# A change to a kernel

A Trainium2 kernel in Tile for eight cores. Each change is traced through the code before it is run; then its result is given, and at the end why.

## The inputs

From the reference program:

~~~python
kernel_name = 'mk_adaln_d1_jaxref_r8_c57417'
~~~

The reference program's inputs, by name, type and shape, before any split over the cores:

~~~text
L0_attn_x: bfloat16 [4, 512, 256]
L0_attn_wq_codes: bfloat16 [256, 2048]
L0_attn_wq_scales: bfloat16 [8, 2048]
L0_attn_bq: bfloat16 [2048]
L0_attn_wk_codes: bfloat16 [256, 2048]
L0_attn_wk_scales: bfloat16 [8, 2048]
L0_attn_bk: bfloat16 [2048]
L0_attn_wv_codes: bfloat16 [256, 2048]
L0_attn_wv_scales: bfloat16 [8, 2048]
L0_attn_bv: bfloat16 [2048]
L0_attn_wo_codes: bfloat16 [2048, 256]
L0_attn_wo_scales: bfloat16 [64, 256]
L0_attn_bo: bfloat16 [256]
L0_ffn_W: bfloat16 [256, 256]
L0_ffn_gate_w: bfloat16 [8, 256]
L0_ffn_A: bfloat16 [8, 16, 256]
L0_ffn_B: bfloat16 [8, 256, 16]
L0_c: bfloat16 [4, 256]
L0_wmod: bfloat16 [256, 1536]
~~~

## The kernel

This version passes the check below. Parts that the changes do not touch are left out, as marked.

~~~python
import concourse.bass as bass
import concourse.tile as tile
from concourse import mybir
from concourse.libnrt import (
    PhysicalAddress,
    get_dma_mask_from_physical,
    logical_to_physical_core_id,
)
F32 = mybir.dt.float32
F16 = mybir.dt.float16
BF = mybir.dt.bfloat16
ALU = mybir.AluOpType
ACTF = mybir.ActivationFunctionType
AX = mybir.AxisListType.X
POOL = mybir.EngineType.Pool
SCALE = 1.0 / float(128.0**0.5)
HPB = ("core_a", "core_b")
def input_shard_spec():
    cols = (None, "hbm")
    return {
        "L0_attn_x": (HPB, None, None),
        "L0_attn_wq_codes": cols,
# ... lines 23 to 33 left out
    }
def _peer(arm, rank):
    logical = arm.logical - arm.logical % 8 + rank
    phys = logical_to_physical_core_id(logical, arm.node_id_4, trn_type="TRN2")
    mask = get_dma_mask_from_physical(int(arm) % 128, phys)
    return PhysicalAddress.from_phys(phys, node_id=arm.node_id_4), mask
def _mask(arm, src, dst):
    base = arm.logical - arm.logical % 8
    ids = [logical_to_physical_core_id(base + r, arm.node_id_4, trn_type="TRN2") for r in (src, dst)]
    return get_dma_mask_from_physical(ids[0] % 128, ids[1])
def kernel(tc: tile.TileContext, ins: dict, outs: list) -> None:
# ... lines 45 to 47 left out
    with (
        tc.tile_pool(name="const", bufs=1) as cp,
        tc.tile_pool(name="work", bufs=2) as wp,
        tc.tile_pool(name="ps_s", bufs=3, space=bass.MemoryType.PSUM) as ps_s,
        tc.tile_pool(name="ps_t", bufs=2, space=bass.MemoryType.PSUM) as ps_t,
        tc.tile_pool(name="ps_o", bufs=1, space=bass.MemoryType.PSUM) as ps_o,
        tc.tile_pool(name="ps_ot", bufs=1, space=bass.MemoryType.PSUM) as ps_ot,
        tc.tile_pool(name="ps_y", bufs=1, space=bass.MemoryType.PSUM) as ps_y,
    ):
        ENG = mybir.EngineType
        x_sb = cp.tile([128, 4, 256], BF, name="x_sb")
        cc_ = cp.tile([128, 2], BF, name="cc_")
        c01 = cp.tile([128, 4], F32, name="c01")
        wma = cp.tile([128, 2, 512], BF, name="wma")
        wmb = cp.tile([128, 2, 1024], BF, name="wmb")
# ... lines 63 to 66 left out
        for n in ("k", "q", "v"):
            codes[n] = cp.tile([128, 2, 1024], BF, name=f"codes_{n}")
            scb[n] = cp.tile([128, 1024], BF, name=f"scb_{n}")
            w16[n] = cp.tile([128, 2, 1024], F16, name=f"w16_{n}")
        def load_w(eng, n, f0, f1):
            cs = slice(f0 * 512, f1 * 512)
            eng.dma_start(
                out=codes[n][:, :, cs], in_=g[f"w{n}_codes"].rearrange("(p j) n -> p j n", j=2)[:, :, cs]
            )
            eng.dma_start(
                out=scb[n][:, cs],
                in_=g[f"w{n}_scales"][:, cs].unsqueeze(1).broadcast_to([8, 16, (f1 - f0) * 512]),
            )
        def dequant(eng, n, f):
            cs = slice(f * 512, f * 512 + 512)
            eng.tensor_tensor(
                w16[n][:, :, cs], codes[n][:, :, cs],
                scb[n][:, cs].unsqueeze(1).broadcast_to([128, 2, 512]), op=ALU.mult,
            )
        def mod_cols(wm, first, name, step):
            pm = ps_y.tile([128, 256], F32, name="pm", tag="y")
# ... lines 88 to 98 left out
            t = cp.tile([128, 4], F32, name=name)
            nc.vector.tensor_tensor(t[:], pm[:, 0:4], c01[:], op=ALU.add)
            return t
        def stats(src, name):
            n = src.shape[1]
            st = wp.tile([128, n, 6], F32, name=f"st_{name}")
            mv = wp.tile([128, n, 2], F32, name=f"mv_{name}")
            for t in range(n):
                nc.vector.bn_stats(st[:, t], src[:, t])
            for t in range(n):
                nc.vector.bn_aggr(mv[:, t], st[:, t])
            rs = wp.tile([128, n], F32, name=f"rs_{name}")
            nc.scalar.activation(rs[:], mv[:, :, 1], ACTF.Ln, bias=eps[:], scale=1.0)
            nc.scalar.activation(rs[:], rs[:], ACTF.Exp, scale=-0.5)
            return mv, rs
        ones16 = cp.tile([128, 128], F16, name="ones16")
        eps = cp.tile([128, 1], F32, name="eps")
        zer = cp.tile([128, 512], F16, name="zer")
        ident = cp.tile([128, 128], F16, name="ident")
        identb = cp.tile([128, 128], BF, name="identb")
        en = cp.tile([128, 2], F32, name="en")
        silu = cp.tile([128, 2], F16, name="silu")
        xn = cp.tile([128, 4, 256], F16, name="xn")
        hT = cp.tile([128, 2, 512], F16, name="hT")
        V = cp.tile([128, 4, 8, 129], F16, name="V")
        codes_o = cp.tile([128, 8, 256], BF, name="codes_o")
        sco = cp.tile([128, 8, 256], BF, name="sco")
        x_own = cp.tile([128, 2, 256], BF, name="x_own")
        bo_b = cp.tile([128, 256], BF, name="bo_b")
        rows = cp.tile([24, 128], BF, name="rows")
        fw = cp.tile([128, 2, 256], BF, name="fw")
        fa = cp.tile([128, 256], BF, name="fa")
        fg = cp.tile([8, 256], BF, name="fg")
        fb = cp.tile([128, 2, 8, 16], BF, name="fb")
        cols = cp.tile([128, 24], F32, name="cols")
        bqs = cp.tile([128, 8], F32, name="bqs")
        bvc = cp.tile([128, 8], F16, name="bvc")
        with tc.manual_schedule():
# ... lines 137 to 152 left out
            for b in range(4):
                nc.sync.dma_start(
                    out=sco[b * 32 : b * 32 + 32], in_=scv[b].unsqueeze(0).broadcast_to([32, 8, 256])
                )
            nc.sync.dma_start(out=fw[:], in_=g["ffn_W"].rearrange("(j p) n -> p j n", p=128))
# ... lines 158 to 166 left out
            nc.gpsimd.affine_select(
                out=ident[:], in_=ones16[:], compare_op=ALU.is_equal, fill=0.0, base=0,
                pattern=[[-1, 128]], channel_multiplier=1,
            )
# ... lines 171 to 174 left out
            par_v = nc.vector.snap(nc.vector.partition_id() % 2)
            nc.gpsimd.memset(c01[:, 0:2], 0.0)
            nc.gpsimd.memset(c01[:, 2:4], 1.0)
            wps = ps_o.tile([128, 512], F32, name="wps", tag="o")
            def warm(n, w=512):
                for _ in range(n):
                    nc.tensor.matmul(
                        wps[:, 0:w], lhsT=ones16[:], rhs=zer[:, 0:w], start=True, stop=True
                    )
            warm(9)
            nc.vector.tensor_copy(identb[:], ident[:])
            mvs, rss_ = [], []
            for hf in range(2):
                mv = cp.tile([128, 2, 2], F32, name=f"mv1_{hf}")
                st = cp.tile([128, 2, 6], F32, name=f"st1_{hf}")
                rs = cp.tile([128, 2], F32, name=f"rs1_{hf}")
# ... lines 191 to 194 left out
                if hf == 0:
                    nc.gpsimd.tensor_scalar(en[:], cc_[:], -1.0, 80.0, op0=ALU.mult, op1=ALU.min)
                    nc.scalar.activation(en[:], en[:], ACTF.Exp)
                    nc.gpsimd.tensor_scalar(en[:], en[:], 1.0, None, op0=ALU.add)
                nc.scalar.activation(rs[:], mv[:, :, 1], ACTF.Ln, bias=eps[:], scale=1.0)
                nc.scalar.activation(rs[:], rs[:], ACTF.Exp, scale=-0.5)
                mvs.append(mv)
                rss_.append(rs)
            nb = cp.tile([128, 2], F32, name="nb")
            def norm_v(t):
                mv, rs = mvs[t // 2], rss_[t // 2]
                nc.vector.tensor_scalar(
                    xn[:, t], x_sb[:, t], mv[:, t % 2, 0:1], rs[:, t % 2 : t % 2 + 1],
                    op0=ALU.subtract, op1=ALU.mult,
                )
            def norm_a(t):
                mv, rs = mvs[t // 2], rss_[t // 2]
                b = nb[:, t // 2 : t // 2 + 1]
                nc.vector.scalar_tensor_tensor(
                    b, mv[:, 1, 0:1], -1.0, rs[:, 1:2], op0=ALU.mult, op1=ALU.mult
                )
                nc.scalar.activation(xn[:, t], x_sb[:, t], ACTF.Identity, bias=b, scale=rs[:, 1:2])
# ... lines 217 to 222 left out
            ph = [ps_t.tile([128, 512], F16, name=f"ph{j}", tag="pt") for j in range(2)]
            def tr(t):
                for j in range(2):
                    nc.tensor.transpose(
                        ph[j][:, t * 128 : (t + 1) * 128], xn[:, t, j::2], ident[:]
                    )
            tr(0)
# ... lines 230 to 236 left out
            for hf in range(2):
                dst = slice(hf * 256, hf * 256 + 256)
                off_v, off_a = ((p * 256 if hf else (1 - p) * 256) for p in (par_v, par_a))
                nc.vector.tensor_scalar(
                    hT[:, 0, dst], ph[0][:, bass.ds(off_v, 256)],
                    moda[:, 2:3], moda[:, 0:1], op0=ALU.mult, op1=ALU.add,
                )
                nc.scalar.activation(
                    hT[:, 1, dst], ph[1][:, bass.ds(off_a, 256)], ACTF.Identity,
                    bias=moda[:, 1:2], scale=moda[:, 3:4],
                )
            pr = ps_ot.tile([128, 1024], BF, name="pr", tag="ot")
            nc.tensor.transpose(pr[:, 0:24], rows[:], identb[0:24, 0:24])
            warm(3)
            nc.vector.tensor_copy(cols[:], pr[:, 0:24])
            nc.vector.tensor_scalar(bqs[:], cols[:, 8:16], SCALE, None, op0=ALU.mult)
            dequant(nc.vector, "q", 0)
            dequant(nc.vector, "v", 0)
# ... lines 255 to 258 left out
            nc.gpsimd.dma_start(
                out=x_own[:],
                in_=g["x"][0, bass.ds(par_g * 256, 256), :].rearrange("(t p) d -> p t d", p=128),
            )
            nc.gpsimd.dma_start(out=bo_b[:], in_=g["bo"][None, :].broadcast_to([128, 256]))
            nc.gpsimd.dma_start(out=fg[:], in_=g["ffn_gate_w"][:, :])
            nc.gpsimd.memset(V[:, :, :, 128:129], 1.0)
        mb = cp.tile([128, 4, 2], F32, name="mb")
        modb = mb[:].rearrange("p a b -> p (a b)")[:, 2:6]
        ga16 = cp.tile([128, 256], F16, name="ga16")
        wos = cp.tile([128, 8, 256], F16, name="wos")
        wo16 = cp.tile([128, 8, 256], F16, name="wo16")
        brow = cp.tile([128, 256], F16, name="brow")
        gbo = cp.tile([128, 256], F16, name="gbo")
        fws = cp.tile([128, 2, 256], F16, name="fws")
        fas = cp.tile([128, 256], F16, name="fas")
        fgs = cp.tile([8, 256], F16, name="fgs")
        fbs = cp.tile([128, 2, 128], F16, name="fbs")
        wallc = cp.tile([128, 2, 392], F16, name="wallc")
        sbh = cp.tile([128, 4], F16, name="sbh")
        sbw = cp.tile([128, 392], F32, name="sbw")
        mnw = cp.tile([128, 392], F32, name="mnw")
        wall = cp.tile([128, 2, 520], F16, name="wall")
        def mod_b():
            pm = ps_y.tile([128, 256], F32, name="pmb", tag="y")
            for m in range(8):
                for j in range(2):
                    nc.tensor.matmul(
                        pm[:, m : m + 1], lhsT=wmb[:, j, m * 128 : m * 128 + 128],
                        rhs=silu[:, j : j + 1], start=(j == 0), stop=(j == 1),
                    )
            nc.vector.tensor_copy(mb[:], pm[:, 0:8].rearrange("p (a b) -> p a b", b=2))
            nc.vector.tensor_scalar(mb[:, 2], mb[:, 2], 1.0, None, op0=ALU.add)
            gg = mb[:, 0::3]
            g2 = cp.tile([128, 2, 2], F32, name="g2")
            sg = cp.tile([128, 2, 2], F32, name="sg")
            nc.vector.tensor_scalar(sg[:], gg, 0.0, 0.5, op0=ALU.is_ge, op1=ALU.subtract)
            nc.vector.tensor_scalar(g2[:], gg, 2.0, None, op0=ALU.mult)
            nc.vector.scalar_tensor_tensor(g2[:], g2[:], -1.0, g2[:], op0=ALU.mult, op1=ALU.max)
            nc.vector.scalar_tensor_tensor(gg, g2[:], 0.5, sg[:], op0=ALU.max, op1=ALU.mult)
            dg = cp.tile([128, 2, 128], F16, name="dg")
            for j in range(2):
                nc.vector.tensor_scalar(dg[:, j], ident[:], mb[:, 0, j : j + 1], None, op0=ALU.mult)
            return dg
        def mod_c(dg):
            pg = ps_y.tile([128, 256], F32, name="pg", tag="y")
            nc.tensor.matmul(
                pg[:], lhsT=ones16[:], rhs=dg[:].rearrange("p a b -> p (a b)"), start=True, stop=True
            )
            nc.scalar.activation(ga16[:], pg[:], ACTF.Copy)
        def ffn_prep():
            for j in range(2):
                nc.gpsimd.tensor_scalar(
                    fws[:, j], fw[:, j], mb[:, 3, j : j + 1], 1.0, op0=ALU.mult, op1=ALU.mult
                )
                nc.gpsimd.tensor_scalar(
                    fbs[:, j], fb[:, j].rearrange("p e r -> p (e r)"), mb[:, 3, j : j + 1], 16.0,
                    op0=ALU.mult, op1=ALU.mult,
                )
            nc.gpsimd.tensor_copy(fas[:], fa[:])
            nc.gpsimd.tensor_copy(fgs[:], fg[:])
            nc.gpsimd.tensor_copy(sbh[:], modb)
        def ffn_rows(k):
            p = ps_s.tile([128, 392], F32, name="psb", tag="s")
            for j in range(2):
                c = 2 * k + j
                nc.tensor.matmul(
                    p[:], lhsT=sbh[:, c : c + 1].broadcast_to([128, 128]), rhs=wall[:, j, 0:392],
                    start=(j == 0), stop=(j == 1),
                )
            if k:
                nc.scalar.activation(mnw[:], p[:], ACTF.Copy, scale=1.0 / 256)
            else:
                nc.scalar.activation(sbw[:], p[:], ACTF.Copy)
        def ffn_centre(j):
            t = wp.tile([128, 392], F32, name="wsc")
            nc.gpsimd.tensor_scalar(
                t[:], wall[:, j, 0:392], modb[:, 2 + j : 3 + j], 1.0, op0=ALU.mult, op1=ALU.mult
            )
            nc.gpsimd.tensor_tensor(wallc[:, j], t[:], mnw[:], op=ALU.subtract)
        def wo_first(q):
            sl = slice(2 * q, 2 * q + 2)
            nc.gpsimd.tensor_tensor(wos[:, sl], codes_o[:, sl], sco[:, sl], op=ALU.mult)
        def wo_second(q):
            sl = slice(2 * q, 2 * q + 2)
            nc.gpsimd.tensor_tensor(
                wo16[:, sl], wos[:, sl], ga16[:].unsqueeze(1).broadcast_to([128, 2, 256]),
                op=ALU.mult,
            )
        def bias_row():
            pb = ps_s.tile([128, 512], F32, name="pb", tag="s")
            for h in range(8):
                nc.tensor.matmul(
                    pb[:, 0:256], lhsT=bvc[:, h : h + 1].broadcast_to([128, 128]), rhs=wo16[:, h],
                    start=(h == 0), stop=False,
                )
            nc.tensor.matmul(pb[:, 0:256], lhsT=ident[:], rhs=gbo[:], start=False, stop=True)
            nc.scalar.activation(brow[:], pb[:, 0:256], ACTF.Copy)
        def ffn_weights(j):
            pf = ps_s.tile([128, 520], F16, name="pf", tag="s")
            cs = slice(j * 128, (j + 1) * 128)
            for o_ in range(2):
                nc.tensor.transpose(pf[:, o_ * 128 : (o_ + 1) * 128], fws[:, o_, cs], ident[:])
            nc.tensor.transpose(pf[:, 256:264], fgs[:, cs], ident[0:8, 0:8])
            nc.tensor.transpose(pf[:, 264:392], fas[:, cs], ident[:])
            nc.tensor.transpose(pf[:, 392:520], fbs[:, j], ident[:])
            nc.vector.tensor_copy(wall[:, j], pf[:])
        KT = cp.tile([128, 8, 512], F16, name="KT")
        QT = cp.tile([128, 8, 512], F16, name="QT")
        def proj(n, h):
            if True:
                p = ps_s.tile([128, 512], F32, name="pkq", tag="s")
                for j in range(2):
                    nc.tensor.matmul(
                        p[:], lhsT=w16[n][:, j, h * 128 : (h + 1) * 128], rhs=hT[:, j],
                        start=(j == 0), stop=(j == 1),
                    )
                if n == "k":
                    nc.scalar.activation(
                        KT[:, h], p[:], ACTF.Identity, bias=cols[:, h : h + 1], scale=1.0
                    )
                elif h < 4:
                    nc.vector.tensor_scalar(
                        QT[:, h], p[:], SCALE, bqs[:, h : h + 1], op0=ALU.mult, op1=ALU.add
                    )
                else:
                    nc.scalar.activation(
                        QT[:, h], p[:], ACTF.Identity, bias=bqs[:, h : h + 1], scale=SCALE
                    )
        def proj_v(f, t):
            p = ps_t.tile([128, 512], F32, name="pv", tag="pt")
            for j in range(2):
                nc.tensor.matmul(
                    p[:], lhsT=hT[:, j, t * 128 : (t + 1) * 128],
                    rhs=w16["v"][:, j, f * 512 : (f + 1) * 512], start=(j == 0), stop=(j == 1),
                )
            dst = V[:, t, f * 4 : f * 4 + 4, 0:128]
            src = p[:].rearrange("p (h d) -> p h d", d=128)
            if (f, t) in ((0, 1), (1, 1), (1, 2), (1, 3)):
                nc.scalar.activation(dst, src, ACTF.Copy)
            else:
                nc.vector.tensor_copy(dst, src)
        U = {}
        units = [(qt, hp) for qt in (0, 2, 1, 3) for hp in range(4)]
        nu = len(units)
        def st_a(u, heads=(0, 1)):
            qt, hp = u
            d = U.setdefault(u, {})
            if heads[0] == 0:
                d["pexp"] = wp.tile([128, 2, 512], F16, name="pexp", bufs=3)
                d["nm"] = wp.tile([128, 2], F32, name="nm", bufs=4)
            nm = d["nm"]
            for i in heads:
                h = hp * 2 + i
                s = ps_s.tile([128, 512], F32, name="s", tag="s")
                nc.tensor.matmul(
                    s[:], lhsT=QT[:, h, qt * 128 : (qt + 1) * 128], rhs=KT[:, h], start=True, stop=True
                )
                nc.vector.tensor_reduce(nm[:, i : i + 1], s[:], AX, ALU.max, negate=True)
                nc.scalar.activation(
                    d["pexp"][:, i], s[:], ACTF.Exp, bias=nm[:, i : i + 1], scale=1.0
                )
        def st_b(u):
            d = U[u]
            pt = ps_t.tile([128, 2, 512], F16, name="pt", tag="pt")
            for i in range(2):
                for j in range(4):
                    nc.tensor.transpose(
                        pt[:, i, j * 128 : (j + 1) * 128], d["pexp"][:, i, j * 128 : (j + 1) * 128], ident[:]
                    )
            d["ptsb"] = wp.tile([128, 2, 512], F16, name="ptsb", bufs=3)
            nc.vector.tensor_copy(d["ptsb"][:], pt[:])
        def st_c(u):
            qt, hp = u
            d = U[u]
            pool, tag = (ps_s, "s") if u == units[-2] else (ps_o, "o")
            o = d["o"] = pool.tile([128, 2, 129], F32, name="o", tag=tag)
            for i in range(2):
                h = hp * 2 + i
                for j in range(4):
                    nc.tensor.matmul(
                        o[:, i], lhsT=d["ptsb"][:, i, j * 128 : (j + 1) * 128], rhs=V[:, j, h],
                        start=(j == 0), stop=(j == 3),
                    )
            rc = d["rc"] = wp.tile([128, 2, 1], F32, name="rc", bufs=4)
            nc.vector.reciprocal(rc[:], o[:, :, 128:129])
            d["on"] = wp.tile([128, 2, 128], F16, name="on", bufs=3)
            if u in (units[0], units[-3]):
                nc.vector.tensor_tensor(
                    d["on"][:], o[:, :, 0:128], rc[:].broadcast_to([128, 2, 128]), op=ALU.mult
                )
        def st_n(u):
            d = U[u]
            if u != units[0]:
                for i in range(2):
                    nc.scalar.activation(
                        d["on"][:, i], d["o"][:, i, 0:128], ACTF.Copy, scale=d["rc"][:, i]
                    )
        L = {}
        def last_b(i):
            d = U[units[-1]]
            pt = ps_t.tile([128, 512], F16, name="ptl", tag="pt")
            for j in range(4):
                nc.tensor.transpose(
                    pt[:, j * 128 : (j + 1) * 128], d["pexp"][:, i, j * 128 : (j + 1) * 128], ident[:]
                )
            t = L["p", i] = wp.tile([128, 512], F16, name=f"ptl{i}")
            nc.vector.tensor_copy(t[:], pt[:])
        def last_c():
            d = U[units[-1]]
            o = ps_s.tile([128, 2, 129], F32, name="ol", tag="s")
            for i in range(2):
                for j in range(4):
                    nc.tensor.matmul(
                        o[:, i], lhsT=L["p", i][:, j * 128 : (j + 1) * 128], rhs=V[:, j, 6 + i],
                        start=(j == 0), stop=(j == 3),
                    )
            rc = wp.tile([128, 2, 1], F32, name="rcl")
            nc.vector.reciprocal(rc[:], o[:, :, 128:129])
            d["on"] = wp.tile([128, 2, 128], F16, name="on", bufs=3)
            nc.vector.tensor_tensor(
                d["on"][:], o[:, :, 0:128], rc[:].broadcast_to([128, 2, 128]), op=ALU.mult
            )
        def st_t(u):
            d = U[u]
            pool, tag = (ps_t, "pt") if u == units[-1] else (ps_ot, "ot")
            ot = d["ot"] = pool.tile([128, 2, 128], F16, name="ot", tag=tag)
            for i in range(2):
                nc.tensor.transpose(ot[:, i], d["on"][:, i], ident[:])
        def st_e(u):
            d = U[u]
            d["osb"] = wp.tile([128, 2, 128], F16, name="osb", bufs=3)
            if u == units[-1]:
                nc.vector.tensor_copy(d["osb"][:], d["ot"][:])
            else:
                nc.scalar.activation(d["osb"][:], d["ot"][:], ACTF.Copy)
        Y = {}
        xob = cp.tile([128, 2, 256], F16, name="xob")
        def st_y(u):
            qt, hp = u
            d = U.pop(u)
            if hp == 0 and qt < 3:
                Y[qt] = ps_y.tile([128, 256], F32, name="y", tag="y")
            if hp == 0 and qt == 3:
                Y[3] = [
                    ps_y.tile([128, 128], F32, name="y3a", tag="y"),
                    ps_s.tile([128, 128], F32, name="y3b", tag="s"),
                ]
            def mm(lhsT, rhs, start, stop):
                if qt < 3:
                    nc.tensor.matmul(Y[qt][:], lhsT=lhsT, rhs=rhs, start=start, stop=stop)
                else:
                    for c in range(2):
                        nc.tensor.matmul(
                            Y[3][c][:], lhsT=lhsT, rhs=rhs[:, c * 128 : (c + 1) * 128],
                            start=start, stop=stop,
                        )
            for i in range(2):
                osb = d["osb"][:, i]
                mm(osb, wo16[:, hp * 2 + i], hp == 0 and i == 0, qt == 3 and hp == 3 and i == 1)
            if qt < 2 and hp == 3:
                mm(ident[:], brow[:], False, True)
            if qt == 2 and hp == 3:
                mm(ident[:], xob[:, 0], False, False)
                mm(ident[:], recv[:, 0], False, True)
            if qt == 3 and hp == 1:
                mm(ident[:], xob[:, 1], False, False)
            if qt == 3 and hp == 2:
                mm(ident[:], recv[:, 1], False, False)
        ysend = cp.tile([128, 2, 256], F16, name="ysend")
        recv = cp.tile([128, 2, 256], F16, name="recv")
        F = {0: {}, 1: {}}
        def f_stats(t):
            d = F[t]
            mv = d["mv"] = wp.tile([128, 2], F32, name="mv2")
            if t == 0:
                st = wp.tile([128, 6], F32, name="st2")
                nc.vector.bn_stats(st[:], d["x2"][:])
            else:
                st = wp.tile([128, 2, 6], F32, name="st3")
                x2h = d["x2h"] = wp.tile([128, 256], F16, name="x2h")
                nc.vector.bn_stats(st[:, 1], Y[3][1][:])
                nc.scalar.activation(x2h[:, 0:128], Y[3][0][:], ACTF.Copy)
                nc.vector.bn_stats(st[:, 0], Y[3][0][:])
                nc.scalar.activation(x2h[:, 128:256], Y[3][1][:], ACTF.Copy)
            nc.vector.bn_aggr(mv[:], st[:])
        def f_rstd(t):
            d = F[t]
            rs = d["rs"] = wp.tile([128, 1], F32, name="rs2")
            nc.scalar.activation(rs[:], d["mv"][:, 1:2], ACTF.Ln, bias=eps[:], scale=1.0)
            nc.scalar.activation(rs[:], rs[:], ACTF.Exp, scale=-0.5)
        def f_copy(t):
            d = F[t]
            x2 = d["x2"] = wp.tile([128, 256], F32, name="x2")
            if t == 0:
                nc.scalar.activation(x2[:], Y[2][:], ACTF.Copy)
            else:
                for c in range(2):
                    nc.scalar.activation(x2[:, c * 128 : (c + 1) * 128], Y[3][c][:], ACTF.Copy)
        def f_half(t):
            d = F[t]
            d["x2h"] = wp.tile([128, 256], F16, name="x2h")
            nc.gpsimd.tensor_copy(d["x2h"][:], d["x2"][:])
        def f_x2s(t):
            d = F[t]
            d["x2s"] = wp.tile([128, 256], F32, name="x2s")
            nc.gpsimd.tensor_tensor(d["x2s"][:], d["x2"][:], sbw[:, 0:256], op=ALU.add)
        def f_mm0(t):
            d = F[t]
            f = ps_s.tile([128, 392], F32, name="f0", tag="s")
            for j in range(2):
                nc.tensor.matmul(f[:], lhsT=d["xT"][:, j], rhs=wallc[:, j], start=(j == 0), stop=(j == 1))
            fs = wp.tile([128, 392], F32, name="fs")
            nc.scalar.activation(fs[:], f[:], ACTF.Copy, scale=d["rs"][:])
            nc.gpsimd.tensor_tensor(fs[:, 256:392], fs[:, 256:392], sbw[:, 256:392], op=ALU.add)
            d["lg"], d["hA"] = fs[:, 256:264], fs[:, 264:392]
            pre = wp.tile([128, 256], F32, name="pre")
            nc.gpsimd.tensor_tensor(pre[:], fs[:, 0:256], d["x2s"][:], op=ALU.add)
            d["pre"] = pre
        def f_tr(t):
            d = F[t]
            p2 = d["p2"] = ps_t.tile([128, 2, 128], F16, name="p2", tag="pt")
            for j in range(2):
                nc.tensor.transpose(p2[:, j], d["x2h"][:, j * 128 : (j + 1) * 128], ident[:])
        def f_xT(t):
            d = F[t]
            d["xT"] = wp.tile([128, 2, 128], F16, name="xT")
            if t == 0:
                nc.scalar.activation(d["xT"][:], d["p2"][:], ACTF.Copy)
            else:
                nc.vector.tensor_copy(d["xT"][:], d["p2"][:])
        def f_mm(t):
            d = F[t]
            xT = d["xT"]
            f = d["f"] = ps_s.tile([128, 512], F32, name="f", tag="s")
            f1 = ps_s.tile([128, 256], F32, name="f1", tag="s")
# ... lines 595 to 603 left out
        def f_lg(t):
            d = F[t]
            if t == 1:
                lg = wp.tile([128, 8], F32, name="lg")
                nc.vector.scalar_tensor_tensor(
                    lg[:], d["f"][:, 0:8], d["rs"][:], sbw[:, 256:264], op0=ALU.mult, op1=ALU.add
                )
                d["lg"] = lg[:]
            lg = d["lg"]
            nm1 = wp.tile([128, 1], F32, name="nm1")
            nc.vector.tensor_reduce(nm1[:], lg, AX, ALU.max, negate=True)
            ex = d["ex"] = wp.tile([128, 8], F32, name="ex")
            nc.scalar.activation(ex[:], lg, ACTF.Exp, bias=nm1[:], scale=1.0)
            m8 = d["m8"] = wp.tile([128, 8], F32, name="m8")
            nc.vector.max(m8[:], lg)
        def f_hA(t):
            d = F[t]
            hA = wp.tile([128, 128], F16, name="hA")
            d["hA"] = hA[:]
            nc.vector.scalar_tensor_tensor(
                hA[:], d["f"][:, 8:136], d["rs"][:], sbw[:, 264:392], op0=ALU.mult, op1=ALU.add
            )
        def f_pre(t):
            d = F[t]
            p0 = wp.tile([128, 256], F32, name="p0")
            nc.scalar.activation(p0[:], d["f1"], ACTF.Copy, scale=d["rs"][:])
            pre = d["pre"] = wp.tile([128, 256], F32, name="pre")
            nc.gpsimd.tensor_tensor(pre[:], p0[:], d["x2s"][:], op=ALU.add)
        def f_hw(t):
            d = F[t]
            em = wp.tile([128, 8], F32, name="em")
            ss = d["ss"] = wp.tile([128, 1], F32, name="ss")
            nc.vector.scalar_tensor_tensor(
                em[:], d["lg"], d["m8"][:, 1:2], d["ex"][:], op0=ALU.is_ge, op1=ALU.mult,
                accum_out=ss[:],
            )
            hw = wp.tile([128, 8, 16], F16, name="hw")
            nc.vector.tensor_tensor(
                hw[:], d["hA"].rearrange("p (e r) -> p e r", r=16),
                em[:].unsqueeze(2).broadcast_to([128, 8, 16]), op=ALU.mult,
            )
            d["hw"] = hw
        def f_p3(t):
            d = F[t]
            p3 = d["p3"] = ps_t.tile([128, 128], F16, name="p3", tag="pt")
            nc.tensor.transpose(p3[:], d["hw"][:].rearrange("p e r -> p (e r)"), ident[:])
        def f_hwT(t):
            d = F[t]
            rss = d["rss"] = wp.tile([128, 1], F32, name="rss")
            hwT = d["hwT"] = wp.tile([128, 128], F16, name="hwT")
            if t == 0:
                nc.scalar.activation(hwT[:], d["p3"][:], ACTF.Copy)
            else:
                nc.vector.tensor_copy(hwT[:], d["p3"][:])
            nc.vector.reciprocal(rss[:], d["ss"][:])
        def f_phw(t):
            d = F[t]
            ph_ = d["ph"] = ps_s.tile([128, 512], F32, name="phw", tag="s")
            nc.tensor.matmul(ph_[:, 0:256], lhsT=d["hwT"][:], rhs=wall[:, :, 392:520], start=True, stop=True)
        def f_x3(t):
            d = F[t]
            x3 = d["x3"] = cp.tile([128, 256], BF, name=f"x3_{t}")
            nc.vector.scalar_tensor_tensor(
                x3[:], d["ph"][:, 0:256], d["rss"][:], d["pre"][:], op0=ALU.mult, op1=ALU.add
            )
        def warm_tail():
            w = ps_o.tile([128, 512], F32, name="wt", tag="o")
            for _ in range(18):
                nc.tensor.matmul(w[:, 0:128], lhsT=ones16[:], rhs=zer[:, 0:128], start=True, stop=True)
        gath = cp.tile([128, 2, 8, 256], BF, name="gath")
        with tc.collective(
            replica_groups=[list(range(8))], shared_outs=[recv[:], gath[:]], sems=4
        ) as cc:
            def gather(t):
                sem = cc.sems[2 + t]
                x3 = F[t]["x3"]
                for arm in tc.SwitchCoreId([POOL]):
                    rank = arm.logical % 8
                    if rank == 0:
                        nc.gpsimd.tensor_copy(gath[:, t, 0], x3[:])
                        total = sum(bin(_mask(arm, r, 0)).count("1") for r in range(1, 8))
                        cc.wait_inc(sem, total, acquire=[gath[:, t]])
                    else:
                        pa, mask = _peer(arm, 0)
                        cc.remote_dma(
                            gath[:, t, rank], x3[:], remote_sem=sem, pid=pa.pnc,
                            routing_id=pa.rid, dma_engine_mask=mask,
                        )
            def send_half(t):
                for arm in tc.SwitchCoreId([POOL]):
                    pa, mask = _peer(arm, (arm.logical % 8) ^ 1)
                    cc.remote_dma(
                        recv[:, t], ysend[:, t], remote_sem=cc.sems[t], pid=pa.pnc,
                        routing_id=pa.rid, dma_engine_mask=mask,
                    )
                    if arm.logical % 8 and t == 0:
                        nc.gpsimd.memset(gath[:], 0.0)
                    cc.wait_inc(cc.sems[t], bin(mask).count("1"), acquire=[recv[:, t]])
            def on(k, f):
                if 0 <= k < nu:
                    f(units[k])
            def after_y(k):
                if 0 <= k < nu and units[k][1] == 3:
                    qt = units[k][0]
                    if qt < 2:
                        nc.scalar.activation(ysend[:, qt], Y[qt][:], ACTF.Copy)
                        send_half(qt)
            def step(i):
                pr = i < 3
                fs = FS.get(i, ((), (), ()))
                on(i - 3, st_n)
                if i == 0:
                    st_a(units[0], (0,))
                    proj_v(0, 0)
                    st_a(units[0], (1,))
                    proj_v(0, 1)
                else:
                    on(i, st_a)
                for f in fs[0]:
                    f(0)
                on(i - 1, st_b)
                if i == 2:
                    nc.vector.tensor_copy(bvc[:], cols[:, 16:24])
                    M["dg"] = mod_b()
                for f in fs[1]:
                    f(0)
                on(i - 3, st_t)
                if pr:
                    proj("k", 2 * i + 2)
                on(i - 2, st_c)
                if pr:
                    proj("q", 2 * i + 2)
                if 0 < i < 4:
                    proj_v(i // 2, 2 * (i % 2))
                on(i - 3, st_e)
                if pr:
                    proj("k", 2 * i + 3)
                on(i - 4, st_y)
                if pr:
                    proj("q", 2 * i + 3)
                if 0 < i < 4:
                    proj_v(i // 2, 2 * (i % 2) + 1)
                if i == 2:
                    mod_c(M["dg"])
                    for q in range(4):
                        wo_second(q)
                    nc.gpsimd.tensor_scalar(gbo[:], bo_b[:], 0.5, None, op0=ALU.mult)
                    nc.gpsimd.tensor_tensor(gbo[:], gbo[:], ga16[:], op=ALU.mult)
                    ffn_prep()
                if i in (7, 8):
                    ffn_weights(i - 7)
                if i in (9, 10):
                    ffn_rows(10 - i)
                if i == 9:
                    ffn_centre(0)
                    ffn_centre(1)
                if i == 5:
                    bias_row()
                if i == 6:
                    nc.gpsimd.tensor_tensor(xob[:], x_own[:], brow[:].unsqueeze(1).broadcast_to([128, 2, 256]), op=ALU.add)
                after_y(i - 4)
                for f in fs[2]:
                    f(0)
            M = {}
            FS = {
                11: ((), (), (f_copy, f_half)),
                12: ((), (), (f_tr,)),
# ... lines 771 to 773 left out
            with tc.manual_schedule():
# ... lines 775 to 779 left out
                for i in range(nu - 1):
                    step(i)
                n = nu - 1
                on(n - 3, st_n)
                on(n, st_a)
                on(n - 1, st_b)
                on(n - 3, st_t)
                on(n - 2, st_c)
                on(n - 3, st_e)
                last_b(0)
                on(n - 4, st_y)
                after_y(n - 4)
                last_b(1)
                on(n - 2, st_t)
                on(n - 2, st_e)
                on(n - 1, st_c)
                f_lg(0)
                on(n - 1, st_n)
                last_c()
                on(n - 3, st_y)
                f_hw(0)
                on(n - 1, st_t)
                on(n - 1, st_e)
                on(n, st_t)
                on(n, st_e)
                on(n - 2, st_y)
                f_p3(0)
                on(n - 1, st_y)
                f_hwT(0)
                on(n, st_y)
                f_phw(0)
                f_stats(1)
# ... lines 812 to 819 left out
                f_x2s(1)
                f_lg(1)
                f_hA(1)
                f_pre(1)
                f_hw(1)
                f_p3(1)
                f_hwT(1)
                f_phw(1)
                f_x3(1)
# ... lines 829 to 833 left out
~~~

## The check

Each version is built for the chip and then run in the instruction-level simulator with its race detector on. The run must end, and the outputs must be finite and agree with the reference within bounds. A version can fail by a data race, a semaphore race, a deadlock, NaN or inf, wrong values, a read of memory that it has not written, or a refusal by the build. The simulator fills memory that was never written with NaN and refuses most reads of bytes that still belong to an earlier tile. Tile gives a tile its slot at its first write; tiles of one tag take their slots in the order in which the code first writes them, while other ready work may be reordered; a deadlock over slots is found when the kernel is built.

## Change 1, to the kernel above

~~~diff
--- before.py
+++ after.py
@@ -50,8 +50,7 @@
         tc.tile_pool(name="work", bufs=2) as wp,
         tc.tile_pool(name="ps_s", bufs=3, space=bass.MemoryType.PSUM) as ps_s,
         tc.tile_pool(name="ps_t", bufs=2, space=bass.MemoryType.PSUM) as ps_t,
-        tc.tile_pool(name="ps_o", bufs=1, space=bass.MemoryType.PSUM) as ps_o,
-        tc.tile_pool(name="ps_ot", bufs=1, space=bass.MemoryType.PSUM) as ps_ot,
+        tc.tile_pool(name="ps_o", bufs=2, space=bass.MemoryType.PSUM) as ps_o,
         tc.tile_pool(name="ps_y", bufs=1, space=bass.MemoryType.PSUM) as ps_y,
     ):
         ENG = mybir.EngineType
@@ -120,7 +119,7 @@
         silu = cp.tile([128, 2], F16, name="silu")
         xn = cp.tile([128, 4, 256], F16, name="xn")
         hT = cp.tile([128, 2, 512], F16, name="hT")
-        V = cp.tile([128, 4, 8, 129], F16, name="V")
+        V = cp.tile([128, 4, 8, 128], F16, name="V")
         codes_o = cp.tile([128, 8, 256], BF, name="codes_o")
         sco = cp.tile([128, 8, 256], BF, name="sco")
         x_own = cp.tile([128, 2, 256], BF, name="x_own")
@@ -175,7 +174,7 @@
             par_v = nc.vector.snap(nc.vector.partition_id() % 2)
             nc.gpsimd.memset(c01[:, 0:2], 0.0)
             nc.gpsimd.memset(c01[:, 2:4], 1.0)
-            wps = ps_o.tile([128, 512], F32, name="wps", tag="o")
+            wps = ps_y.tile([128, 512], F32, name="wps", tag="y")
             def warm(n, w=512):
                 for _ in range(n):
                     nc.tensor.matmul(
@@ -245,7 +244,7 @@
                     hT[:, 1, dst], ph[1][:, bass.ds(off_a, 256)], ACTF.Identity,
                     bias=moda[:, 1:2], scale=moda[:, 3:4],
                 )
-            pr = ps_ot.tile([128, 1024], BF, name="pr", tag="ot")
+            pr = ps_o.tile([128, 1024], BF, name="pr", tag="o")
             nc.tensor.transpose(pr[:, 0:24], rows[:], identb[0:24, 0:24])
             warm(3)
             nc.vector.tensor_copy(cols[:], pr[:, 0:24])
@@ -262,7 +261,6 @@
             )
             nc.gpsimd.dma_start(out=bo_b[:], in_=g["bo"][None, :].broadcast_to([128, 256]))
             nc.gpsimd.dma_start(out=fg[:], in_=g["ffn_gate_w"][:, :])
-            nc.gpsimd.memset(V[:, :, :, 128:129], 1.0)
         mb = cp.tile([128, 4, 2], F32, name="mb")
         modb = mb[:].rearrange("p a b -> p (a b)")[:, 2:6]
         ga16 = cp.tile([128, 256], F16, name="ga16")
@@ -279,6 +277,7 @@
         sbw = cp.tile([128, 392], F32, name="sbw")
         mnw = cp.tile([128, 392], F32, name="mnw")
         wall = cp.tile([128, 2, 520], F16, name="wall")
+        M = {}
         def mod_b():
             pm = ps_y.tile([128, 256], F32, name="pmb", tag="y")
             for m in range(8):
@@ -330,12 +329,15 @@
                 nc.scalar.activation(mnw[:], p[:], ACTF.Copy, scale=1.0 / 256)
             else:
                 nc.scalar.activation(sbw[:], p[:], ACTF.Copy)
-        def ffn_centre(j):
-            t = wp.tile([128, 392], F32, name="wsc")
-            nc.gpsimd.tensor_scalar(
-                t[:], wall[:, j, 0:392], modb[:, 2 + j : 3 + j], 1.0, op0=ALU.mult, op1=ALU.mult
-            )
-            nc.gpsimd.tensor_tensor(wallc[:, j], t[:], mnw[:], op=ALU.subtract)
+        def ffn_centre(k):
+            j = k // 2
+            if k % 2 == 0:
+                t = M["wsc"] = wp.tile([128, 392], F32, name="wsc")
+                nc.gpsimd.tensor_scalar(
+                    t[:], wall[:, j, 0:392], modb[:, 2 + j : 3 + j], 1.0, op0=ALU.mult, op1=ALU.mult
+                )
+            else:
+                nc.gpsimd.tensor_tensor(wallc[:, j], M["wsc"][:], mnw[:], op=ALU.subtract)
         def wo_first(q):
             sl = slice(2 * q, 2 * q + 2)
             nc.gpsimd.tensor_tensor(wos[:, sl], codes_o[:, sl], sco[:, sl], op=ALU.mult)
@@ -392,7 +394,7 @@
                     p[:], lhsT=hT[:, j, t * 128 : (t + 1) * 128],
                     rhs=w16["v"][:, j, f * 512 : (f + 1) * 512], start=(j == 0), stop=(j == 1),
                 )
-            dst = V[:, t, f * 4 : f * 4 + 4, 0:128]
+            dst = V[:, t, f * 4 : f * 4 + 4]
             src = p[:].rearrange("p (h d) -> p h d", d=128)
             if (f, t) in ((0, 1), (1, 1), (1, 2), (1, 3)):
                 nc.scalar.activation(dst, src, ACTF.Copy)
@@ -405,8 +407,9 @@
             qt, hp = u
             d = U.setdefault(u, {})
             if heads[0] == 0:
-                d["pexp"] = wp.tile([128, 2, 512], F16, name="pexp", bufs=3)
+                d["pexp"] = wp.tile([128, 2, 512], F16, name="pexp", bufs=4)
                 d["nm"] = wp.tile([128, 2], F32, name="nm", bufs=4)
+                d["sum"] = [wp.tile([128, 1], F32, name=f"sum{i}", bufs=4) for i in range(2)]
             nm = d["nm"]
             for i in heads:
                 h = hp * 2 + i
@@ -416,7 +419,16 @@
                 )
                 nc.vector.tensor_reduce(nm[:, i : i + 1], s[:], AX, ALU.max, negate=True)
                 nc.scalar.activation(
-                    d["pexp"][:, i], s[:], ACTF.Exp, bias=nm[:, i : i + 1], scale=1.0
+                    d["pexp"][:, i], s[:], ACTF.Exp, bias=nm[:, i : i + 1], scale=1.0,
+                    accum_out=d["sum"][i][:],
+                )
+        def st_r(u, eng, heads=(0, 1)):
+            d = U[u]
+            for i in heads:
+                rc = wp.tile([128, 1], F32, name=f"rc{i}", bufs=4)
+                nc.vector.reciprocal(rc[:], d["sum"][i][:])
+                eng.tensor_scalar(
+                    d["pexp"][:, i], d["pexp"][:, i], rc[:], 1.0, op0=ALU.mult, op1=ALU.mult
                 )
         def st_b(u):
             d = U[u]
@@ -432,28 +444,17 @@
             qt, hp = u
             d = U[u]
             pool, tag = (ps_s, "s") if u == units[-2] else (ps_o, "o")
-            o = d["o"] = pool.tile([128, 2, 129], F32, name="o", tag=tag)
+            o = d["o"] = pool.tile([128, 2, 128], F32, name="o", tag=tag)
             for i in range(2):
-                h = hp * 2 + i
                 for j in range(4):
                     nc.tensor.matmul(
-                        o[:, i], lhsT=d["ptsb"][:, i, j * 128 : (j + 1) * 128], rhs=V[:, j, h],
+                        o[:, i], lhsT=V[:, j, hp * 2 + i], rhs=d["ptsb"][:, i, j * 128 : (j + 1) * 128],
                         start=(j == 0), stop=(j == 3),
                     )
-            rc = d["rc"] = wp.tile([128, 2, 1], F32, name="rc", bufs=4)
-            nc.vector.reciprocal(rc[:], o[:, :, 128:129])
-            d["on"] = wp.tile([128, 2, 128], F16, name="on", bufs=3)
-            if u in (units[0], units[-3]):
-                nc.vector.tensor_tensor(
-                    d["on"][:], o[:, :, 0:128], rc[:].broadcast_to([128, 2, 128]), op=ALU.mult
-                )
-        def st_n(u):
+        def st_e(u):
             d = U[u]
-            if u != units[0]:
-                for i in range(2):
-                    nc.scalar.activation(
-                        d["on"][:, i], d["o"][:, i, 0:128], ACTF.Copy, scale=d["rc"][:, i]
-                    )
+            d["osb"] = wp.tile([128, 2, 128], F16, name="osb", bufs=3)
+            nc.scalar.activation(d["osb"][:], d["o"][:], ACTF.Copy)
         L = {}
         def last_b(i):
             d = U[units[-1]]
@@ -464,34 +465,18 @@
                 )
             t = L["p", i] = wp.tile([128, 512], F16, name=f"ptl{i}")
             nc.vector.tensor_copy(t[:], pt[:])
-        def last_c():
-            d = U[units[-1]]
-            o = ps_s.tile([128, 2, 129], F32, name="ol", tag="s")
-            for i in range(2):
-                for j in range(4):
-                    nc.tensor.matmul(
-                        o[:, i], lhsT=L["p", i][:, j * 128 : (j + 1) * 128], rhs=V[:, j, 6 + i],
-                        start=(j == 0), stop=(j == 3),
-                    )
-            rc = wp.tile([128, 2, 1], F32, name="rcl")
-            nc.vector.reciprocal(rc[:], o[:, :, 128:129])
-            d["on"] = wp.tile([128, 2, 128], F16, name="on", bufs=3)
-            nc.vector.tensor_tensor(
-                d["on"][:], o[:, :, 0:128], rc[:].broadcast_to([128, 2, 128]), op=ALU.mult
-            )
-        def st_t(u):
-            d = U[u]
-            pool, tag = (ps_t, "pt") if u == units[-1] else (ps_ot, "ot")
-            ot = d["ot"] = pool.tile([128, 2, 128], F16, name="ot", tag=tag)
-            for i in range(2):
-                nc.tensor.transpose(ot[:, i], d["on"][:, i], ident[:])
-        def st_e(u):
-            d = U[u]
-            d["osb"] = wp.tile([128, 2, 128], F16, name="osb", bufs=3)
-            if u == units[-1]:
-                nc.vector.tensor_copy(d["osb"][:], d["ot"][:])
+        def last_c(i):
+            o = ps_o.tile([128, 128], F32, name="ol", tag="o")
+            for j in range(4):
+                nc.tensor.matmul(
+                    o[:], lhsT=V[:, j, 6 + i], rhs=L["p", i][:, j * 128 : (j + 1) * 128],
+                    start=(j == 0), stop=(j == 3),
+                )
+            t = L["o", i] = wp.tile([128, 128], F16, name=f"osl{i}")
+            if i == 0:
+                nc.scalar.activation(t[:], o[:], ACTF.Copy)
             else:
-                nc.scalar.activation(d["osb"][:], d["ot"][:], ACTF.Copy)
+                nc.vector.tensor_copy(t[:], o[:])
         Y = {}
         xob = cp.tile([128, 2, 256], F16, name="xob")
         def st_y(u):
@@ -514,7 +499,7 @@
                             start=start, stop=stop,
                         )
             for i in range(2):
-                osb = d["osb"][:, i]
+                osb = L["o", i][:] if u == units[-1] else d["osb"][:, i]
                 mm(osb, wo16[:, hp * 2 + i], hp == 0 and i == 0, qt == 3 and hp == 3 and i == 1)
             if qt < 2 and hp == 3:
                 mm(ident[:], brow[:], False, True)
@@ -698,6 +683,9 @@
                     )
                     if arm.logical % 8 and t == 0:
                         nc.gpsimd.memset(gath[:], 0.0)
+            def recv_half(t):
+                for arm in tc.SwitchCoreId([POOL]):
+                    pa, mask = _peer(arm, (arm.logical % 8) ^ 1)
                     cc.wait_inc(cc.sems[t], bin(mask).count("1"), acquire=[recv[:, t]])
             def on(k, f):
                 if 0 <= k < nu:
@@ -711,26 +699,26 @@
             def step(i):
                 pr = i < 3
                 fs = FS.get(i, ((), (), ()))
-                on(i - 3, st_n)
                 if i == 0:
                     st_a(units[0], (0,))
                     proj_v(0, 0)
                     st_a(units[0], (1,))
                     proj_v(0, 1)
                 else:
-                    on(i, st_a)
+                    st_a(units[i], (0,))
+                    st_r(units[i - 1], nc.vector if i - 1 in SV else nc.gpsimd)
+                    st_a(units[i], (1,))
                 for f in fs[0]:
                     f(0)
-                on(i - 1, st_b)
+                on(i - 2, st_b)
                 if i == 2:
                     nc.vector.tensor_copy(bvc[:], cols[:, 16:24])
                     M["dg"] = mod_b()
                 for f in fs[1]:
                     f(0)
-                on(i - 3, st_t)
                 if pr:
                     proj("k", 2 * i + 2)
-                on(i - 2, st_c)
+                on(i - 3, st_c)
                 if pr:
                     proj("q", 2 * i + 2)
                 if 0 < i < 4:
@@ -754,9 +742,10 @@
                     ffn_weights(i - 7)
                 if i in (9, 10):
                     ffn_rows(10 - i)
-                if i == 9:
-                    ffn_centre(0)
-                    ffn_centre(1)
+                if 9 <= i < 13:
+                    ffn_centre(i - 9)
+                if i == 10:
+                    recv_half(0)
                 if i == 5:
                     bias_row()
                 if i == 6:
@@ -764,7 +753,7 @@
                 after_y(i - 4)
                 for f in fs[2]:
                     f(0)
-            M = {}
+            SV = (0, 1, 2, 3, 4, 5)
             FS = {
                 11: ((), (), (f_copy, f_half)),
                 12: ((), (), (f_tr,)),
@@ -780,32 +769,33 @@
                 for i in range(nu - 1):
                     step(i)
                 n = nu - 1
-                on(n - 3, st_n)
-                on(n, st_a)
-                on(n - 1, st_b)
-                on(n - 3, st_t)
-                on(n - 2, st_c)
+                st_a(units[n], (0,))
+                st_r(units[n - 1], nc.vector)
+                st_a(units[n], (1,))
+                on(n - 2, st_b)
+                on(n - 3, st_c)
                 on(n - 3, st_e)
-                last_b(0)
+                st_r(units[n], nc.vector, (0,))
                 on(n - 4, st_y)
                 after_y(n - 4)
+                on(n - 1, st_b)
+                f_lg(0)
+                last_b(0)
+                on(n - 2, st_c)
+                on(n - 2, st_e)
+                st_r(units[n], nc.vector, (1,))
+                on(n - 1, st_c)
                 last_b(1)
-                on(n - 2, st_t)
-                on(n - 2, st_e)
-                on(n - 1, st_c)
-                f_lg(0)
-                on(n - 1, st_n)
-                last_c()
+                on(n - 1, st_e)
                 on(n - 3, st_y)
                 f_hw(0)
-                on(n - 1, st_t)
-                on(n - 1, st_e)
-                on(n, st_t)
-                on(n, st_e)
+                last_c(0)
+                f_p3(0)
+                last_c(1)
                 on(n - 2, st_y)
-                f_p3(0)
+                f_hwT(0)
+                recv_half(1)
                 on(n - 1, st_y)
-                f_hwT(0)
                 on(n, st_y)
                 f_phw(0)
                 f_stats(1)
~~~

### Trace

1. The diff, hunk by hunk.
 - Pools: `ps_ot` goes and `ps_o` gets `bufs=2`. `V` shrinks from 129 to 128 columns.
 - `wps` moves from `ps_o` tag "o" to `ps_y` tag "y" (one slot). `pr` moves from "ot" to "o". The memset of V's ones column goes.
 - `M = {}` moves up. `ffn_centre(k)` is split in four. `proj_v` writes 128-wide rows.
 - `st_a`: `pexp` bufs 4, new `sum0`/`sum1`, `accum_out`. New `st_r` scales `pexp` by `rc0`/`rc1`.
 - `st_c` swaps operands and makes o transposed. `st_n`, `st_t` and the reciprocal go. `st_e` copies `d["o"]`.
 - `last_c(i)` fills `L["o", i]`, and `st_y` reads it for the last unit.
 - The receive wait moves to `recv_half`. `step` delays `st_b` to i-2 and `st_c` to i-3. `SV` is added and the tail is reordered.

2. PSUM banks: before, 3+2+1+1+1 = 8; after, 3+2+2+1 = 8. All fit. `wps` is [128,512] F32, 2048 bytes, one bank, so the "y" slot stays one bank.

3. Tag "y", in code order. First writer: `warm(9)` into `wps`. Last: `st_y`'s `Y[qt]` and `y3a`. Between them come `pm` in `mod_cols`, `pmb` and `pg`. Question: does `wps` end before `pm` starts?
 `warm(3)` after `nc.tensor.transpose(pr[:, 0:24], ...)` writes the same `wps` tile. The `hT` lines above it read `moda[:, 2:3]` and `moda[:, 0:1]`, so `moda` exists in Python before `warm(3)`.
 `moda` is four columns wide, as `mod_cols` returns it: `tensor_tensor(t[:], pm[:, 0:4], c01[:], op=ALU.add)`. The call itself is in left-out lines, but its name, its width and `wma` fit no other producer.

4. Could `pm` be written before `warm(9)`, so that the order is pm, wps? The modulation needs `silu`, which follows `en`. `en` is computed in the `hf == 0` branch, after `warm(9)` in the code. So the modulation matmuls stand after that, and before `hT`. The code order is `warm(9)` on `wps`, `pm` matmuls, `moda`, `hT`, `pr`, `warm(3)` on `wps`.

5. Slot values for tag "y", one slot.
 - `warm(9)`: `wps` takes slot 0.
 - `pm`'s first matmul needs a free slot. `wps` is released only when all its accessors are done, `warm(3)` among them.
 - `warm(3)` stands later on the same engine, in the same `with tc.manual_schedule():` block.
 If the block keeps the written order on TensorE, `pm` waits for `warm(3)` and `warm(3)` stands behind `pm`: a cycle. Before the change `wps` lay in "o", whose next tile came only in `st_c`, so there was no conflict.

6. Could ready work be moved ahead and break the cycle? `warm(3)` reads only `ones16` and `zer`, so by data it is ready at any time. Outside a manual schedule the scheduler could pull it ahead of `pm`. Here the lines stand in a manual schedule, whose purpose is the written order. That leaves some doubt, but the written order closes the cycle.

7. Attention algebra. `lhsT=V[:, j, h]` is [k, d] and `rhs` is P transposed, [k, q], so the output is [d, q]. `st_y` uses `osb` as `lhsT` [d, q] with `wo16` [d, n]. This is right, and N = 128. The o groups for i=0 and i=1 share a bank but run one after the other. The second start clears bits and not data, as the Trainium skill's PSUM page states, so o[:, 0] stays.

8. Normalisation: `accum_out` sums the exponentials in fp32 along the free dimension, which the skill's ScalarE page supports. `st_r` takes the reciprocal on VectorE and scales `pexp` with a [128,1] fp32 scalar from SBUF. GpSimd touches no PSUM there. For unit i, `st_r` is in step i+1 and `st_b` in step i+2: transposed after scaling. In the tail `st_r(units[15], (0,))` precedes `last_b(0)` and `(1,)` precedes `last_b(1)`. Closed.

9. Pipeline trips. Step 3: `st_a(3)`, `st_r(2)`, `st_b(1)`, `st_c(0)`, `st_e(0)`. V for heads 0 and 1 is written by `proj_v(0, 0..3)` in steps 0 and 1. Step 14: `st_b(12)`, `st_c(11)`, `st_y(10)`. Tail: `st_b(13)`, `st_c(12)`, `st_y(11)`, `st_b(14)`, `st_c(13)`, `st_c(14)`, then `last_c`. No unit is missed. At most three `pexp` live in four slots, two `ptsb` in three.

10. Other slots. "o" has two: `pr` ends at `cols`, and each o is evacuated by `st_e` in its own step. The two `ol` tiles come after o of unit 13 is read. o of unit 14 in "s" is read by `st_e` before `y3b` is written. Closed.

11. Ones column: nothing reads V[..., 128] any more. The bias goes through `bvc`. `on` and `rc` have no readers left.

12. Receives. `send_half(0)` follows `st_y` of unit 3, step 7; `recv_half(0)` is in step 10; unit 7 reads `recv[:, 0]` in step 11. `send_half(1)` follows unit 11; `recv_half(1)` stands before `st_y` of unit 14, which reads `recv[:, 1]`. Each semaphore has one wait of the same count. Both sends precede the waits on each core, so no cross-core cycle is seen.

13. `ffn_centre`: k=0..3 in steps 9 to 12; `mnw` is written in step 9, before k=1 reads it in step 10. `wallc[:, 1]` is ready in step 12 before `fs[2]`, where `f_tr` runs; `f_mm0` needs `xT` from after that. Lines 771 to 773 are left out.

14. Weighing: the data flow, the receives and the other tags hold. The one fault is `wps` in the single "y" slot, held across `pm` until `warm(3)`. The forecast is that the build reports a slot deadlock; the doubt is whether the manual schedule lets `warm(3)` move ahead.

Verdict before the run: it deadlocks (chance of passing: 24 in 100).

### Result

The version deadlocked.

~~~text
concourse.bass_interp.DeadlockException: Deadlock detected!
Tile pm_235 (needed by I-236, InstMatmult from kernel.py::94) is waiting for a slot of tag 'y' of pool 'ps_y' (bufs=1); all of that tag's slots are held by wps_190.
If the tiles on a line above must be live at the same time, raise bufs= for their tag or give some of them another tag.
Core 0, ins I-237, InstMatmult from kernel.py::94 deadlocked waiting for instruction I-236, InstMatmult from kernel.py::94 to start in instruction I-237
Core 0, ins I-238, InstMatmult from kernel.py::94 deadlocked waiting for instruction I-237, InstMatmult from kernel.py::94 to start in instruction I-238
~~~

## Trying a fix

Step 5 of the trace found this fault: `pm_235`, needed by I-236, waits for the one slot of tag "y", which `wps_190` holds; I-237 and I-238 queue behind. `wps` needs a slot outside "y". The two-slot tag "o" holds both `wps` and `pr`.

~~~diff
--- before.py
+++ after.py
@@ -175,5 +175,5 @@
             nc.gpsimd.memset(c01[:, 0:2], 0.0)
             nc.gpsimd.memset(c01[:, 2:4], 1.0)
-            wps = ps_y.tile([128, 512], F32, name="wps", tag="y")
+            wps = ps_o.tile([128, 512], F32, name="wps", tag="o")
             def warm(n, w=512):
                 for _ in range(n):
~~~

`wps` takes one slot of "o" and `pr` the other, so `warm(3)` runs while `pm` has "y" to itself. The first attention tile of "o" comes in step 3, after both have ended. Banks stay 3+2+2+1 = 8, and both tiles fill exactly one. The remaining risk is a fault hidden behind the deadlock, in the reordered tail, the later receives or the left-out lines; the printed order shows none. Chance of passing: 84 in 100.

The patched version passed the check.

The run confirms that the slot cycle is gone and that the check finds no second fault behind it; the patched version was not run on a chip. The patch cures the fault and adds no ordering. It gives up only the move of `wps` to "y". "`wps` needs a slot outside "y"" is too strong: a separate tile for `warm(3)`, written after `pm`, would likely let `wps` end early, though no run tested that and the left-out lines may hold further calls of `warm`.

## Why change 1 failed

Tile frees a slot only when the last use of its tile is done, and under `tc.manual_schedule()` TensorE keeps the written order. There, a tile whose first write on TensorE needs the only slot of a tag between two TensorE writes of the tile that holds it therefore closes a cycle. Before the change `wps` had the tag "o" of `ps_o`, whose next printed tile came only in `st_c`, after `warm(3)`.

On a chip. The build stops while the instructions are being ordered, so no program exists and nothing reaches a chip.

The trace in hindsight. The forecast was right, by the real cause, and step 5 decided it. Steps 3 and 4 placed the `mod_cols` call and the `silu` writer by inference, since both are left out. The message confirms that `pm` comes while `wps` is still held, though it says nothing of the `silu` writer. The result settles step 6's doubt: no `warm(3)` was moved ahead to free the slot. Step 11's "`on` and `rc` have no readers left" is true only of `d["on"]` and `d["rc"]`; the local `rc` of `st_r` is read by `eng.tensor_scalar`. Step 12's "Both sends precede the waits on each core" holds only for each semaphore by itself: `recv_half(0)` in step 10 stands before `send_half(1)` in the tail. No cycle follows from that, since on each core `send_half(0)` in step 7 stands before `recv_half(0)`, and `send_half(1)` before `recv_half(1)`; `cc.wait_inc` here only declares the count and holds no engine, and later accesses of `recv[:, t]` wait for it. The trace named no second fault, and the patched version showed none.

To carry over. When a change moves a scratch tile to another pool tag, find the tile's last use and check whether another tile of that tag is first written between the scratch tile's first write and that last use with no further slot free. That other tile then waits, which can close a cycle where a remaining use of the scratch tile depends on it or stands behind it in an engine's order. Under a manual schedule, a later write to the scratch tile on the engine that makes the waiting first write closes the cycle.
